# A change to a kernel

A Trainium2 kernel in raw Bass. Each change is traced through the code before it is run; then its result is given, and at the end why.

## The inputs

From the reference program:

~~~python
kernel_name = 'mk_gnn_preln_d4_gnn_r32_cd4fd2'
~~~

The reference program's inputs, by name, type and shape:

~~~text
x: float32 [3125, 64]
src: int32 [53125]
dst: int32 [53125]
edge_attr_64: float32 [53125, 64]
edge_weight: float32 [53125]
L1_gnn_W: float32 [64, 64]
L1_gnn_b: float32 [64]
L2_gnn_W_self: float32 [64, 64]
L2_gnn_W_neigh: float32 [64, 64]
L3_gnn_msg_W1: float32 [192, 128]
L3_gnn_msg_b1: float32 [128]
L3_gnn_msg_W2: float32 [128, 64]
L3_gnn_msg_b2: float32 [64]
L3_gnn_node_W1: float32 [128, 128]
L3_gnn_node_b1: float32 [128]
L3_gnn_node_W2: float32 [128, 64]
L3_gnn_node_b2: float32 [64]
L3_gnn_ln_scale: float32 [64]
L3_gnn_ln_offset: float32 [64]
~~~

## The kernel

This version passes the check below. Parts that the changes do not touch are left out, as marked.

~~~python
from contextlib import ExitStack
import concourse.bass as bass
from concourse import mybir
F32 = mybir.dt.float32
F16 = mybir.dt.float16
BF16 = mybir.dt.bfloat16
I32 = mybir.dt.int32
ALU = mybir.AluOpType
ACT = mybir.ActivationFunctionType
AX = mybir.AxisListType
N = 3125
E = 53125
D = 64
HID = 128
P = 128
NC = -(-N // P)
NPAD = NC * P
LASTN = N - (NC - 1) * P
T = -(-E // P)
FULL = E // P
TAIL = E - FULL * P
G = 4
Q = 4
IT = T // (G * Q)
ROUNDS = -(-NC // 4)
LAST_GROUP = T // G - 1
LAST_EDGES = E - LAST_GROUP * G * P
EPS = 1e-5
W = 128
assert T == G * Q * IT
WIDE = -(-N // 16) * 16
LAST_ROWS = WIDE - (NC - 1) * P
PAIRS = T // 2
PW = 20
PC = NC * PW
PS = 8
FIRST, SECOND = 12, 16
SHIFT = PW - SECOND
SUBWIN = ((0, FIRST), (SHIFT, PW))
ITB = PAIRS // PS
AW = N - 1 + PW
KC = 20
SUB, KS = 32, 6
SUBS = P // SUB
KD = SUBS * KS
TK = T + KC
NOWHERE = 4000
NO_KEY = 512
GW = 42
RP = 3 * GW
SPAN = 4 * P
HIGH = -(-N // SPAN)
MADE = (1, 2, 3)
NM = len(MADE)
NODES_LAG = 5
OUTS = (slice(0, T // (G * Q) - NODES_LAG), slice(T // (G * Q) - NODES_LAG, NC))
SCALE = 1024.0
GROUPS = T // G
EARLY = 3 * 4 * P + 12
HALVES = (slice(0, 12), slice(12, NC))
PIECES = (slice(0, 7), slice(7, 13), slice(13, 19), slice(19, NC))
# ... lines 62 to 67 stand in the diff
SC = PS * PW
SS = 16
KEYS = 3224
SUMS1 = Q * IT1 + PS * NB
SIDE = 12
FIRST_EARLY = 4
EARLY_STEPS = 8
EARLY_CHUNKS = (*range(0, 8), *range(SIDE, SIDE + 8))
LATE_CHUNKS = (*range(8, SIDE), *range(SIDE + 8, NC))
READY = 7
L2_ORDER = (*range(0, READY), *range(SIDE, SIDE + READY), *range(READY, SIDE), *range(SIDE + READY, NC))
L2_FIRSTS = (0, SIDE, READY, SIDE + READY)
assert NB == IT1 + 2
def sum_step(g):
    return g + Q + min(Q, g // 3)
ADD_LAG = 3
SUM_AT = {sum_step(g): g for g in range(Q * IT1)}
assert len(SUM_AT) == Q * IT1 and max(SUM_AT) < NB * Q
def sums_added(step):
    groups = sum(1 for at in SUM_AT if at + ADD_LAG < step)
    halves = sum(1 for at in range(2 * Q, step) if at % Q >= 2)
    return Q + groups + halves * (PS // 2)
assert PAIRS == PS * ITB and AW % 2 == 0 and AW >= WIDE and THR >= NC
GP = 125
PASS_DEG, PASS_L0, PASS_L1, PASS_L2, PASS_L3 = 0, 1, 4, 5, 6
NPASS = 7
def general_path(nc, sem, base_row, x, src, dst, edge_attr, edge_weight, w1, b1, w2s, w2n, mw1, mb1, mw2, mb2,
                 nw1, nb1, nw2, nb2, ln_scale, ln_offset, out):
    with ExitStack() as ctx:
        def sb(name, shape, dt=F32):
            return ctx.enter_context(nc.sbuf_tensor(name, shape, dt))
        table = nc.dram_tensor("general_table", [N, D], F32, kind="Internal").ap()
        pr_table = nc.dram_tensor("general_pr_table", [N + W, HID], F32, kind="Internal").ap()
        drel_flat = nc.dram_tensor("general_drel_flat", [T * P], F32, kind="Internal").ap()
        raw_dst = sb("general_raw_dst", [P, 4, P], I32)
        raw_src = sb("general_raw_src", [P, 4, P], I32)
        raw_w = sb("general_raw_w", [P, 4, P])
        drel_t = sb("general_drel_t", [P, 4, P])
        src_t = sb("general_src_t", [P, 4, P])
        drel = sb("general_drel", [P, 4 * P])
        src_i = sb("general_src_i", [P, 4 * P], I32)
        wcol = sb("general_wcol", [P, 4 * P])
        ident = sb("general_ident", [P, P])
        iota_i = sb("general_iota_i", [P, P], I32)
        iota_row = sb("general_iota_row", [P, P])
        iota_ip = sb("general_iota_ip", [P, 1], I32)
        iota_p = sb("general_iota_p", [P, 1])
        ones_row = sb("general_ones_row", [1, P])
        neg_half = sb("general_neg_half", [P, NC])
        w1_sb = sb("general_w1_sb", [D, D])
        w2s_sb = sb("general_w2s_sb", [D, D])
        w2n_sb = sb("general_w2n_sb", [D, D])
        w2s_t = sb("general_w2s_t", [D, D])
        w2n_t = sb("general_w2n_t", [D, D])
        mw1_se = sb("general_mw1_se", [P, HID])
        mw1_r = sb("general_mw1_r", [D, HID])
        mb1_sb = sb("general_mb1_sb", [HID, 1])
        mw2_sb = sb("general_mw2_sb", [HID, D])
        mb2_row = sb("general_mb2_row", [1, G, D])
        nw1_h = sb("general_nw1_h", [D, HID])
        nw1_a = sb("general_nw1_a", [D, HID])
        nb1_sb = sb("general_nb1_sb", [HID, 1])
        nw2_sb = sb("general_nw2_sb", [HID, D])
        b1_bc = sb("general_b1_bc", [P, D])
        nb2_bc = sb("general_nb2_bc", [P, D])
        scale_bc = sb("general_scale_bc", [P, D])
        offset_bc = sb("general_offset_bc", [P, D])
        xs = sb("general_xs", [GP, NC, D])
        hs = sb("general_hs", [GP, NC, D])
        cur = sb("general_cur", [GP, NC, D])
        tmp = sb("general_tmp", [GP, NC, D])
        total = sb("general_total", [GP, NC, D])
        st_a = sb("general_st_a", [GP, NC])
        st_b = sb("general_st_b", [GP, NC])
        st_c = sb("general_st_c", [GP, NC])
        deg = sb("general_deg", [GP, NC, 2])
        dinv0 = sb("general_dinv0", [GP, NC])
        dinv0sq = sb("general_dinv0sq", [GP, NC])
        dinv1 = sb("general_dinv1", [GP, NC])
        rdeg = sb("general_rdeg", [GP, NC])
# ... lines 148 to 163 left out
        seg = ctx.enter_context(nc.psum_tensor("general_seg", [P, 4, 512], F32))
# ... lines 165 to 650 left out
def dense_path(nc, sem, base_row, pair_row, x, src, dst, edge_attr, edge_weight, w1, b1, w2s, w2n, mw1, mb1, mw2, mb2,
               nw1, nb1, nw2, nb2, ln_scale, ln_offset, out):
    with ExitStack() as ctx:
# ... lines 654 to 687 left out
        iota_8 = sb("iota_8", [P, P, 8], F16)
        iota_r = sb("iota_r", [P, PC], F16)
# ... lines 690 to 784 left out
        early_parts = [m.rearrange("p (s k d) -> p s k d", k=2, d=D) for m in
                       (iota_8[:, :, :].rearrange("p a k -> p (a k)"), acc_mem[:, KEYS:KEYS + 8 * D].bitcast(F16))]
# ... lines 787 to 813 left out
        seg = ctx.enter_context(nc.psum_tensor("seg", [P, 4, 512], F32))
# ... lines 815 to 993 left out
        def pad_edges(pool):
# ... lines 995 to 1005 left out
            for tile, pattern, per_partition in (
                    (starts, [[SUB, THR]], 0), (iota_p[:, :], [[1, 1]], 1), (iota_8[:, :, :], [[1, P], [0, 8]], 0),
                    (iota_43[:, :], [[1, 1]], 43), (iota_r[:, :], [[1, PC]], 0), (chunk_start[:, :], [[P, NC]], 0)):
# ... lines 1009 to 1056 left out
            pool.sem_inc(ev("w_parts_ready"), 1)
# ... lines 1058 to 1212 left out
                    pr_high(k + 4)
            act.wait_ge(ld_l3, 13 * 16)
            def next_idx(it, q):
                if isinstance(it, int) and it == 0:
                    return
                act.wait_ge(transposed[q % 2], 1 + 2 * it + q // 2)
                copy_idx(it, q)
            def copy_rows(it, q):
                r, k = q % 2, it * 2 + q // 2
                act.wait_ge(transposed[r], k + 3)
                act.wait_ge(hid_done[r], k + 2)
                nc.scalar.copy(x_t[:, r, :], big[:, r, :]).then_inc(x_t_ready[r], 1)
            def hidden(it, q):
                r, k = q % 2, it * 2 + q // 2
                act.wait_ge(hid_done[r], k + 3)
                act.wait_ge(msg_done[0], k)
                nc.scalar.activation(hid_t[:, q, :], big[:, 2 + r, :], ACT.Relu, bias=mb1_sb).then_inc(hid_ready[r], 1)
            def message_relu(it, q):
                if q % 2 == 0:
                    return
                k = it * 2 + q // 2
                act.wait_ge(msg_done[0], k + 2)
                act.wait_ge(msg_done[1], k + 1)
                nc.scalar.activation(msg_t, seg[:, 2, :], ACT.Relu, bias=mb2_sb).then_inc(msg_ready[0], 1)
            def node_relu(it, q):
                if not nodes_done(it, q, 0):
                    return
                act.wait_ge(ev("y1_ps"), it + (1 - NODES_LAG))
                nc.scalar.activation(y1_t[:, 0:P], made[:, 0:P], ACT.Relu, bias=nb1_sb).then_inc(ev("y1_ready"), 1)
            steps(act, [(0, next_idx), (2, node_relu), (3, copy_rows), (4, hidden), (5, message_relu)])
            act.wait_ge(ev("y1_ps"), OUTS[1].start + 1)
            nc.scalar.activation(y1_t[:, :], seg[:, 0, 0:4 * P], ACT.Relu, bias=nb1_sb).then_inc(ev("y1_ready"), 1)
        def on_tensor(pe):
            for free in seg_done + hid_done + msg_done:
                pe.sem_inc(free, 1)
            for free in hid_done:
                pe.sem_inc(free, 1)
            pe.sem_inc(rows_made, NM)
            pe.sem_inc(window_built, PS)
            for free in transposed:
                pe.sem_inc(free, 2)
            pe.wait_ge(fills, FILLS)
            def turn_rows0(b, t, name):
                pe.wait_ge(ev(name + "_ready"), 1)
                for c in range(4):
                    op = nc.tensor.transpose(banks[b][:, c * P:(c + 1) * P], t[:, c * P:(c + 1) * P], ident[:, :])
                op.then_inc(ev("cols_ps"), 1)
            turn_rows0(0, dst_t, "dst_t")
            turn_rows0(1, key_r_t, "key_r_t")
            turn_rows0(2, key_l_t, "key_l_t")
            turn_rows0(3, key_b_t, "key_b_t")
            pe.wait_ge(ev("below_ready"), 1)
            for c in range(4):
                op = nc.tensor.matmul(banks[7][0:1, P:P + THR], ones[:, :], below[:, c * THR:(c + 1) * THR], start=(c == 0), stop=(c == 3))
            op.then_inc(ev("counts_ps"), 1)
            turn_rows0(4, drel_t, "drel_t")
            for c in range(4):
                op = nc.tensor.transpose(banks[6][:, c * P:(c + 1) * P], raw_w[:, c * P:(c + 1) * P], ident[:, :])
            op.then_inc(ev("cols_ps"), 1)
            turn_rows0(5, src_t, "src_t")
            pe.wait_ge(ld_w, 16 * 5)
            pe.wait_ge(ev("ranges_ready"), 1)
            nc.tensor.transpose(banks[7][:, 0:D], w2_cat[:, :], ident[0:D, 0:D]).then_inc(ev("w2_ps"), 1)
            pe.wait_ge(ev("edge_cols"), 3)
            pe.wait_ge(ev("keys_ready"), 1)
            def pair_window(k):
                return big[:, k % 4, 0:PC].rearrange("p (s d) -> p s d", d=PW)
            def sub_hots(hots, i, wide):
                return hots[:, i, 0:NC * wide].rearrange("p (s d) -> p s d", d=wide)
            def windows(it, degrees):
                for k in range(PS):
                    h = k // 4
                    if k % 4 == 0:
                        pe.wait_ge(lanes_ready, it * 2 + (h + 1))
                    pe.wait_ge(hot_r_ready, it * PS + (k + 1))
                    pe.wait_ge(window_kept, it * PS + (k + 1))
                    for j, (low, high) in enumerate(SUBWIN):
                        nc.tensor.matmul(pair_window(k)[:, :, low:high], hot_l[:, h, :, (2 * k + j) % 8],
                                         sub_hots(hot_r, 2 * (k % 4) + j, high - low),
                                         start=(j == 0), stop=True, skip_group_check=(j == 1))
# ... lines 1293 to 1298 stand in the diff
                        pe.wait_ge(ev("deg_kept"), it - 1)
                        for u in range(SUBS):
                            for t in range(u * KS, (u + 1) * KS):
                                op = nc.tensor.matmul(seg[u * SUB:(u + 1) * SUB, 0, 0:4], hot_d[:, :, t], w_near[:, t, :],
                                                      start=(t == u * KS), stop=(t == (u + 1) * KS - 1))
                        op.then_inc(hot_d_used, 1)
            windows(0, False)
            with pe.Fori(1, ITB) as it:
                windows(it, True)
            pe.wait_ge(window_kept, PAIRS + 4)
            def turn2(k):
                pe.wait_ge(ev("nb_ready"), k + 1)
                if k >= 2:
                    pe.wait_ge(ev("h_t_L2"), k - 1)
                for c in range(4 * k, min(4 * k + 4, NC)):
                    op = nc.tensor.transpose(seg[:, k % 2, (c % 4) * P:(c % 4 + 1) * P], h_nb[:, c, :], ident[:, :])
                op.then_inc(ev("h_ps_L2"), 1)
            def weigh2(k):
                pe.wait_ge(ev("h_t_L2"), k + 1)
                for c in range(4 * k, min(4 * k + 4, NC)):
                    op = nc.tensor.matmul(round_rows(k)[:, c % 4, :], turn2_ring[:, k % 2, (c % 4) * P:(c % 4 + 1) * P], w2_t[:, :],
                                          start=True, stop=True)
                op.then_inc(ev("turn2_used"), 1)
            def dense_sums(n):
                parts = x_parts[n % 2]
                order = range(NC) if n < 3 else L2_ORDER
                firsts = [piece.start for piece in (PIECES if n == 0 else BANKS)] if n < 3 else L2_FIRSTS
                earlier = [0, len(PIECES), len(PIECES) + ROUNDS, len(PIECES) + 2 * ROUNDS][n]
                def turn_round(k):
                    pe.wait_ge(ev("sums_t"), n * ROUNDS + k + 1)
                    if n == 3 and k >= 4:
                        pe.wait_ge(ev("rows2_read"), k - 3)
                    elif n * ROUNDS + k >= 4:
                        pe.wait_ge(ev("sums_read"), n * ROUNDS + k - 3)
                    for c in range(4 * k, min(4 * k + 4, NC)):
                        wide = min(P, WIDE - c * P)
                        op = nc.tensor.transpose(big[0:wide, (n * ROUNDS + k) % 4, (c % 4) * P:(c % 4 + 1) * P],
                                                 sums_t[:, k % 2, (c % 4) * P:(c % 4) * P + wide], ident[:, :])
                    op.then_inc(ev("sums_nodes"), 1)
                for k in range(ROUNDS):
                    cols = min(4 * P, WIDE - 4 * k * P)
                    if n * ROUNDS + k >= 2:
                        pe.wait_ge(ev("sums_t"), n * ROUNDS + k - 1)
                    for turn, s in enumerate(order):
                        if n == 3 and k >= 2 and turn == 4:
                            turn2(k - 2)
                        if 0 < k < ROUNDS - 1 and turn == 8:
                            turn_round(k - 1)
                        if n == 3 and k >= 2 and turn == 16:
                            weigh2(k - 2)
                        if k == 0 and s in firsts:
                            pe.wait_ge(ev("parts_ready"), earlier + firsts.index(s) + 1)
                        if n == 3 and s == SS:
                            pe.wait_ge(ev(f"reloaded{k}"), 16)
                        op = nc.tensor.matmul(seg[:, 2 + k % 2, 0:cols], part3(s) if n == 3 else parts[:, s, :, :],
                                              A[:, s, 4 * k * P:4 * k * P + cols], start=(turn == 0), stop=(turn == NC - 1))
                    op.then_inc(ev("sums_ps"), 1)
                turn_round(ROUNDS - 2)
                turn_round(ROUNDS - 1)
            for n in range(3):
                dense_sums(n)
            pe.wait_ge(ev("conv1_in"), 1)
            pe.wait_ge(ev("src_kept"), 1)
            for k in range(ROUNDS):
                if k >= 2:
                    pe.wait_ge(ev("conv1_t"), k - 1)
                for c in range(4 * k, min(4 * k + 4, NC)):
                    op = nc.tensor.transpose(seg[0:D, k % 2, (c % 4) * P:(c % 4 + 1) * P], cur[:, c, :], ident[:, :])
                op.then_inc(ev("conv1_ps"), 1)
            pe.wait_ge(ev("conv1_t"), ROUNDS)
            def weigh_pairs(b, q):
                it = b + ITB
                for k in (2 * q, 2 * q + 1):
                    h = k // 4
                    if k % 4 == 0:
                        pe.wait_ge(lanes_ready, it * 2 + (h + 1))
                    pe.wait_ge(hot_r_ready, it * PS + (k + 1))
                    pe.wait_ge(window_kept, it * PS + (k + 1))
                    for j, (low, high) in enumerate(SUBWIN):
                        for m in range(2):
# ... lines 1379 to 1539 left out
        def on_vector(dve):
# ... lines 1541 to 1566 left out
            def weighted_hots1(it, q):
                dve.wait_ge(seg_done[q], it + 1)
                for j in range(G):
                    t = it * (Q * G) + (q * G + j)
                    op = dve.tensor_scalar(onehot1[q][:, j, :], iota_r[:, 0:GW], drel[:, bass.ds(t, 1)], wcol[:, bass.ds(t, 1)],
                                           ALU.is_equal, ALU.mult)
                op.then_inc(onehot_ready[q], 1)
            def plain_hots(it, q):
# ... lines 1575 to 1578 left out
                dve.tensor_tensor(onehot3[:, q - 1:q + 1, :, :].rearrange("p q j w -> p (q j) w"),
                                  iota_r[:, 0:GW].rearrange("p (a w) -> p a w", a=1).broadcast_to([P, 2 * G, GW]),
# ... lines 1581 to 1598 left out
            def weighted_hots(b, q):
                it = b + ITB
                for k in (2 * q, 2 * q + 1):
                    dve.wait_ge(window_built, it * PS + (k + 5))
                    for j, (low, high) in enumerate(SUBWIN):
                        t = b * (2 * PS) + (T1 + 2 * k + j)
                        wide = NC * (high - low)
                        op = dve.tensor_scalar(hot_r1[:, 2 * (k % 4) + j, 0:wide], iota_r[:, 0:wide], key_r[:, bass.ds(t, 1)],
# ... lines 1607 to 1677 left out
            def choose_rows(it, q):
# ... lines 1679 to 1683 left out
                dve.tensor_scalar(chunk_of[:, u, :], iota_r[:, 0:HIGH], src_high[:, bass.ds(t, 1)], None, ALU.is_equal).then_inc(ev("chunk_found"), 1)
# ... lines 1685 to 1748 left out
            def same_as(out_, keys, lanes, wide):
                return dve.tensor_tensor(out_, keys.rearrange("p (a k) -> p a k", a=1).broadcast_to([P, lanes, wide]),
                                         iota_8[:, 0:lanes, 0:wide], ALU.is_equal)
            def window_hots(it, degrees):
                for h in range(2):
# ... lines 1754 to 1756 left out
                    for k in range(4 * h, 4 * h + 4):
                        dve.wait_ge(window_built, it * PS + (k + 5))
                        for j, (low, high) in enumerate(SUBWIN):
                            wide = NC * (high - low)
                            op = dve.tensor_scalar(hot_r[:, 2 * (k % 4) + j, 0:wide], iota_r[:, 0:wide],
# ... lines 1762 to 2116 left out
~~~

## The check

Each version is built for the chip and then run in the instruction-level simulator with its race detector on. The run must end, and the outputs must be finite and agree with the reference within bounds. A version can fail by a data race, a semaphore race, a deadlock, NaN or inf, wrong values, a read of memory that it has not written, or a refusal by the build. The simulator fills memory that was never written with NaN and refuses most reads of bytes that still belong to an earlier tile.

## Change 1, to the kernel above

~~~diff
--- before.py
+++ after.py
@@ -62,6 +62,7 @@
 BANKS = tuple(slice(4 * k, min(4 * k + 4, NC)) for k in range(ROUNDS))
 THR = SUBS * NC
 FILLS = 10
+WARM = 200
 IT1 = 12
 NB = (T - IT1 * Q * G) // (2 * PS)
 T1 = IT1 * Q * G
@@ -1293,6 +1294,7 @@
                     last = 2 * k - 1 if k else 15
                     nc.tensor.matmul(big[:, k % 4, 0:PC].rearrange("p (s d) -> p s d", d=PW)[:, :, 0], hot_l[:, last // 8, :, last % 8],
                                      hot_b[:, h, :, k % 4], start=False, stop=True, skip_group_check=True).then_inc(window_built, 1)
+                    nc.tensor.matmul(seg[:, 1, 0:WARM], iota_8[:, :, 0], iota_r[:, 0:WARM], start=True, stop=True)
                     if degrees and k == PS - 3:
                         pe.wait_ge(hot_d_ready, it)
                         pe.wait_ge(ev("w_near_ready"), it * SUBS)
~~~

### Trace

1. Hunk 1 adds `WARM = 200`. Hunk 2 adds, in `windows` on the tensor queue, one matmul per `k`. It writes `seg[:, 1, 0:WARM]` (bank 1 of `seg`, 800 bytes, all partitions), reads `iota_8[:, :, 0]` as stationary and `iota_r[:, 0:WARM]` as moving operand, and has no wait and no increment.

2. Operand legality. `iota_8` is `[P, P, 8]` F16, so `iota_8[:, :, 0]` is 128 partitions by 128 columns with a step of 8 elements. `iota_r` is `[P, PC]` F16. N = 3125 gives NC = 25, and PC = 25 * 20 = 500, so 0:200 is inside. The output is 128 rows by 200 fp32, below 512 and inside one bank. Both operands are 16-bit in SBUF. No refusal follows.

3. Who writes the iotas before the first read? The pattern loop under `pad_edges(pool)` names both tiles. The first warm matmul follows `pe.wait_ge(lanes_ready, 1)` and `pe.wait_ge(hot_r_ready, 1)`. The vector engine makes `hot_r` from `iota_r[:, 0:wide]`, and `same_as` compares with `iota_8`. The waits therefore carry the iota writes through the vector engine, provided its own waits, among the left-out lines, do. No unwritten read is indicated.

4. Is `iota_8` overwritten while a warm matmul reads it? `early_parts` aliases `iota_8`. The last warm matmul follows the last `window_built` increment in `windows`, so the increments made there do not cover it. Later PE increments such as `sums_ps` would cover it, since matmuls complete in program order as the Trainium skill's TensorE page states. The writer's wait is left out, so this place stays undecided.

5. Trips. `windows(0, False)` issues warm matmuls for k = 0..7. `pe.Fori(1, ITB)` repeats them for every later `it`. For k = 0, `it` = 0, the queue has passed `edge_cols` 3, `keys_ready` 1, `lanes_ready` 1, `hot_r_ready` 1 and `window_kept` 1; the last is the threshold for a `big` bank. None names bank 1 of `seg`. A middle trip (`it` = 5, k = 4) waits for `window_kept` 45 and `hot_r_ready` 45. The last trip waits on the same semaphores.

6. Neighbours on PSUM. Window matmuls write `big[:, k % 4, 0:PC]`; degree matmuls write `seg[..., 0, 0:4]`; `dense_sums` later writes `seg[:, 2 + k % 2, ...]` and turns rows into `big`. So the printed PE lines do not touch bank 1 of `seg` from the start of the windows until after three `dense_sums`. Is it empty or holding something?

7. The `banks` list is left out, but its order can be tested. Before the windows PE fills banks 0, 1, 2, 3 with dst and the three keys, 4 with drel, 6 with `raw_w`, 5 with `src_t`, and 7 with counts and `w2_cat`. The windows then write all of `big` after `keys_ready`, and `seg` bank 0 after `edge_cols` 3. This fits `banks[0:4]` = `big` and `banks[4:8]` = `seg`, with drel in `seg` bank 0. `banks[5]`, holding the transposed sources from `turn_rows0(5, src_t, "src_t")`, is then `seg[:, 1, :]`.

8. A second line supports that order. After `dense_sums(0..2)` comes `pe.wait_ge(ev("src_kept"), 1)`, directly before the transposes into `seg[0:D, k % 2, ...]`, which are the first printed PE writes to `seg` bank 1 since the setup. A wait on "src kept" there guards evacuation of the source columns. The three `edge_cols` increments are separate, and the early waits do not include `src_kept`.

9. Consequence. On trip k = 0 the warm matmul overwrites columns 0..199 of a bank whose source columns are released only by `src_kept`. The reader is ordered after the transpose through `w2_ps`, and no printed wait puts the new matmul after that read. If the reader runs concurrently, a TensorE write meets an engine read in one bank and quadrant, which the Trainium skill's PSUM page calls a `PSUM_COLLISION`. If the read is always later, source indices are replaced by iota products and values are wrong. The reading line is left out, so whether some left-out chain fixes its place is open.

10. Accumulation. `start=True` clears bits in bank 1 only. The window groups in `big` and the degree groups in `seg` bank 0 keep theirs, so the accumulation with `start=False` is unaffected. Deadlock closes as well: the added instruction waits on nothing and changes no count.

11. Weighing. The leading fault is the unordered write of `seg` bank 1 against evacuation of the source columns, whose only printed guard, `src_kept`, comes much later in the PE queue. Wrong values rank second, should the read be ordered after the windows. The early-parts alias ranks third, undecided. The forecast is a data race on PSUM, with the residual doubt in the left-out `banks` list and reader.

Verdict before the run: it fails with a data race (chance of passing: 14 in 100).

### Result

The version failed with a data race.

~~~text
PsumBankConflict: PSUM bank conflict (core 0): Activation READ(seg) and the earlier PE WRITE(seg) both use PSUM bank 5, partitions 0-31, and nothing orders them: the earlier instruction is PE instruction #1465 and engine Activation is only synchronized with PE instructions through #1464.
Prior Instruction I-3257 :  PE Matmult out=[dt.float32@seg_set+512:[[2048, 128], [1, 200]]] in=[dt.float16@iota_r_set:[[500, 128], [1, 200]], dt.float16@iota_8_set:[[1024, 128], [8, 128]]] start_tensor_calc=True stop_tensor_calc=True tile_size=(128, 128) tile_position=(0, 0) 
Current Instruction I-1839 : ACT TensorCopy wait:S[w_parts_ready]>=1 out=[dt.int32@src_i_set:[[436, 128], [1, 436]]] in=[dt.float32@seg_set+512:[[2048, 128], [1, 436]]]  update:S[src_kept]++1
~~~

## Trying a fix

Step 9 found it: the warm matmul is PE #1465, writing seg+512, bank 5, and the Activation copy that increments `src_kept` reads that bank, synchronized only through #1464. A wait would leave source columns overwritten; the window's own `big` bank, after `window_kept`, is free.

~~~diff
--- before.py
+++ after.py
@@ -1288,4 +1288,5 @@
                     pe.wait_ge(hot_r_ready, it * PS + (k + 1))
                     pe.wait_ge(window_kept, it * PS + (k + 1))
+                    nc.tensor.matmul(big[:, k % 4, 0:WARM], iota_8[:, :, 0], iota_r[:, 0:WARM], start=True, stop=True)
                     for j, (low, high) in enumerate(SUBWIN):
                         nc.tensor.matmul(pair_window(k)[:, :, low:high], hot_l[:, h, :, (2 * k + j) % 8],
@@ -1295,5 +1296,4 @@
                     nc.tensor.matmul(big[:, k % 4, 0:PC].rearrange("p (s d) -> p s d", d=PW)[:, :, 0], hot_l[:, last // 8, :, last % 8],
                                      hot_b[:, h, :, k % 4], start=False, stop=True, skip_group_check=True).then_inc(window_built, 1)
-                    nc.tensor.matmul(seg[:, 1, 0:WARM], iota_8[:, :, 0], iota_r[:, 0:WARM], start=True, stop=True)
                     if degrees and k == PS - 3:
                         pe.wait_ge(hot_d_ready, it)
~~~

The warm matmul now follows the `window_kept` wait that frees its bank and precedes the `window_built` increment. The window's `start=True` clears the bank's bits, and its two parts cover columns 0:12 and 4:20 of every chunk, so no warm value survives. Source columns stay intact, and no count changes. The remaining risk is an iota write or later reuse whose ordering rests on left-out lines; the queue's waits before the matmul are unchanged. Chance of passing: 93 in 100.

The patched version passed the check.

The run confirms that in `big[:, k % 4, 0:WARM]` the matmul neither races nor spoils a value in the simulator; the patched version was not run on a chip. It cures the fault and adds no wait. Each warm matmul keeps its place behind its window's waits but now comes ahead of that window's `window_built` increment. "A wait would leave source columns overwritten" holds for a wait before the copy; a PE wait for `src_kept` before the matmul would likely deadlock.

## Why change 1 failed

A quadrant of a PSUM bank is free for a new write only once the last reader of its contents is ordered before that write. In the kernel before the change, protection came from the queue itself: no printed PE line wrote `seg` bank 1 between the setup transposes and the wait for `src_kept`.

On a chip the Trainium skill's PSUM page makes the overlap a collision with wrong data, and the earlier warm writes replace the sources anyway.

The trace in hindsight. Steps 7 to 9 decided it. Step 7's bank order was inferred from a left-out list; the message's bank 5 and the copy's 436 int32 columns support it for the source columns. PC 500, 800 bytes and threshold 45 hold on a recount.

Step 9 left open where the read stands. The message puts it after #1464. Matmuls and transposes count to 33 in setup, 26 trips of 32 and 25 degree passes of 24, in all 1465, so #1465 is likely the last warm matmul. Overwriting and race then occur together, not as alternatives.

Step 4's doubt about `early_parts` and step 3's left-out vector waits drew no report. The patched version keeps the same iota reads, but now has its own window's `window_built` increment after each of them, so its pass alone does not settle step 4 for the old place.

To carry over. When filler matmuls are added to a PSUM bank that looks idle, find the last reader of its earlier contents and what releases it (here `src_kept`), and check that the filler is ordered after that release. If it cannot be, look for a bank that the queue has already waited for, where the next matmuls begin with `start=True` and write all of the filler's columns before anything reads them.
